# A change to a kernel

A Trainium2 kernel in raw Bass. Each change is traced through the code before it is run; then its result is given, and at the end why.

## The inputs

From the reference program:

~~~python
kernel_name = 'mk_xattn_ffn_d2_seqx_r8_34d2ea'
~~~

The reference program's inputs, by name, type and shape:

~~~text
x: float32 [4, 512, 128]
ctx_1024: float32 [4, 77, 128]
L0_xattn_w_q: float32 [128, 128]
L0_xattn_b_q: float32 [128]
L0_xattn_w_k: float32 [128, 128]
L0_xattn_b_k: float32 [128]
L0_xattn_w_v: float32 [128, 128]
L0_xattn_b_v: float32 [128]
L0_xattn_w_o: float32 [128, 128]
L0_xattn_b_o: float32 [128]
L0_ffn_w_gate: float32 [512, 128]
L0_ffn_w_up: float32 [512, 128]
L0_ffn_w_down: float32 [128, 512]
L1_xattn_Wq: float32 [128, 128]
L1_xattn_bq: float32 [128]
L1_xattn_Wk: float32 [128, 128]
L1_xattn_bk: float32 [128]
L1_xattn_Wv: float32 [128, 128]
L1_xattn_bv: float32 [128]
L1_xattn_Wo: float32 [128, 128]
L1_xattn_bo: float32 [128]
L1_ffn_W_fc: float32 [512, 128]
L1_ffn_b_fc: float32 [512]
L1_ffn_A_fc: float32 [16, 128]
L1_ffn_B_fc: float32 [512, 16]
L1_ffn_W_proj: float32 [128, 512]
L1_ffn_b_proj: float32 [128]
L1_ffn_A_proj: float32 [16, 512]
L1_ffn_B_proj: float32 [128, 16]
~~~

## The kernel

This version passes the check below. Parts that the changes do not touch are left out, as marked.

~~~python
from contextlib import ExitStack
import concourse.bass as bass
from concourse import mybir
F32 = mybir.dt.float32
BF16 = mybir.dt.bfloat16
ALU = mybir.AluOpType
ACT = mybir.ActivationFunctionType
X = mybir.AxisListType.X
RMAX = bass.bass_isa.ReduceOp.max
RADD = bass.bass_isa.ReduceOp.add
B, S, D = 4, 512, 128
CTX = 77
H = 16
DH = D // H
FF = 512
FC = FF // D
RANK = 16
P = 128
TILES = B * S // P
TPB = S // P
HC = 4
NCH = H // HC
SC = HC * CTX
HJ = H * CTX
VW = DH + 1
WC = -(-HJ // P)
WH = 3
TURN = 4
NT = -(-WC // TURN)
VB_W = WC * WH * VW + (H - WH) * VW
REP = 3 * CTX
ROW_PARTS = 3
ROUNDS = 4
LN_EPS = 1e-5
Q_EPS = 1e-5
LORA_SCALE = 2.0
ROUND = 12582912.0
TAKEN = -float(2 ** 120)
ISQ = float(DH) ** -0.5
def start(i):
    return min(i * P, HJ - P)
def first_head(i):
    return min(start(i) // CTX, H - WH)
def place(i):
    return (i - 1) % WC
PA = {}
PB = {}
PC = {}
ROW = {}
R16 = {}
def _lay(table, *parts):
    at = 0
    for name, width in parts:
        table[name] = (at, at + width)
        at += width
    return at
PA_W = _lay(PA, ("ident", P), ("hmask", H), ("bq0", 1), ("bk0", 1), ("bv0", 1), ("vmask", WC * WH), ("wq0", D), ("wk0", D), ("wv0", D), ("wv1", D), ("wo0", D),
            ("ctx", B * CTX))
PB_W = _lay(PB, ("gate", FF), ("up", FF), ("down", FF))
PC_W = _lay(PC, ("wq1", D), ("wk1", D), ("wo1", D), ("bq1", 1), ("bk1", 1), ("bv1", 1), ("bfc", FC), ("fc", FF),
            ("proj", FF))
ROW_W = _lay(ROW, ("bo0", D), ("bo1", D), ("bproj", D))
R16_W = _lay(R16, ("afc", D), ("bfcT", FF), ("aproj", FF), ("bprojT", D))
AT = {"L": 4, "A": 3, "E": 2, "F": 2, "D": 1, "Q": 1, "T": 0, "C": -1, "N": -2}
FIRST, LAST = -AT["A"], TILES + 1
LOOP = (4, 5)
LOOPS = (TILES - AT["L"] - LOOP[0]) // 2
def has(stage, c):
    if stage == "G":
        return c % 2 == 1 and 3 <= c <= LAST
    return 0 <= c + AT[stage] < TILES
class Step:
    def __init__(self, c, j=None):
        self.c, self.j = c, j
    def has(self, stage):
        return has(stage, self.c)
    def plus(self, fixed, per_pair):
        return fixed if self.j is None or per_pair == 0 else self.j * per_pair + fixed
    def done(self, tile, per_tile=1, more=0):
        return self.plus(per_tile * tile + more, 2 * per_tile)
    def loaded(self, tile):
        return self.plus(16 * (tile // 2 + 1), 16)
    def pairs(self, g, per_pair=1, more=0):
        return self.plus(per_pair * g + more, per_pair)
    def batch(self, tile):
        if self.j is None:
            return tile // TPB
        return (self.j + tile // 2) // (TPB // 2)
def standing_for(c):
    return LOOP[c % 2] if LOOP[0] <= c < LOOP[0] + 2 * LOOPS else c
SETUPS = [f"setup{i}" for i in range(7)]
ORDER = [key for i, c in enumerate(range(FIRST, LAST + 1)) for key in SETUPS[i:i + 1] + [c]]
VALUES = ["setup1", "setup3", "setup4", "setup5"]
KEYS = {"setup3": [(0, 1)], "setup4": [(1, 1)], "setup5": [(0, 2), (1, 2)], "setup6": [(0, 3), (1, 3)]}
class Bank:
    def __init__(self, tensors, full, out, setups, names):
        self.tensors, self.full, self.out = tensors, full, out
        self.fixed = {key: setups.get(key, []) for key in SETUPS}
        self.names = names
    def users(self, key):
        if key in self.fixed:
            return self.fixed[key]
        return [n for n in self.names if has(n[0].upper(), key)]
    def turn(self, step, name, back=0):
        key = step.c if not back else step.c - back
        if step.j is not None:
            assert self.users(key) == self.users(key + 2)
        before = sum(len(self.users(k)) for k in ORDER[:ORDER.index(key)])
        return before + self.users(key).index(name), sum(len(self.users(k)) for k in LOOP)
    def slot(self, step, name):
        n, per_pair = self.turn(step, name)
        assert step.j is None or per_pair % len(self.tensors) == 0
        return self.tensors[n % len(self.tensors)]
    def take(self, pe, step, name):
        n, per_pair = self.turn(step, name)
        n -= len(self.tensors) - 1
        if n > 0:
            pe.wait_ge(self.out, step.plus(n, per_pair))
        return self.slot(step, name)
    def see(self, eng, step, name):
        n, per_pair = self.turn(step, name)
        eng.wait_ge(self.full, step.plus(n + 1, per_pair))
        return self.slot(step, name)
    def landed(self, eng, step, name, back=0):
        n, per_pair = self.turn(step, name, back)
        eng.wait_ge(self.out, step.plus(n + 1, per_pair))
    def used(self, eng, step, name, back=0):
        n, per_pair = self.turn(step, name, back)
        eng.wait_ge(self.full, step.plus(n + 1, per_pair))
def build(nc, x, pa, pb, pc, rows, r16, out):
    with ExitStack() as ctx:
        def sb(name, shape, dt=F32):
            return ctx.enter_context(nc.sbuf_tensor(name, shape, dt))
        def sem(name):
            return ctx.enter_context(nc.semaphore(name))
        pa_s, pb_s, pc_s = sb("pa_s", [P, PA_W]), sb("pb_s", [P, PB_W]), sb("pc_s", [P, PC_W])
        row_s, r16_s = sb("row_s", [ROW_PARTS, ROW_W]), sb("r16_s", [RANK, R16_W])
        def part(name):
            for tensor, table in ((pa_s, PA), (pb_s, PB), (pc_s, PC), (r16_s, R16)):
                if name in table:
                    return tensor[:, table[name][0]:table[name][1]]
        def row(name):
            return row_bf[:, 1, ROW[name][0]:ROW[name][1]]
        ident = part("ident")
        ones = sb("ones", [ROW_PARTS, P], BF16)
        row_part = sb("row_part", [ROW_PARTS, ROW_PARTS, ROW_W], BF16)
        row_rest = sb("row_rest", [ROW_PARTS, 2, ROW_W])
        row_own = sb("row_own", [ROW_PARTS, ROW_PARTS, ROW_W], BF16)
        row_zero = sb("row_zero", [ROW_PARTS, ROW_W])
        row_bf = sb("row_bf", [ROW_PARTS, 2, ROW_W], BF16)
        eps, mhalf = sb("eps", [P, 1]), sb("mhalf", [P, 1])
        wsum = sb("wsum", [P, 8])
        wtot = sb("wtot", [P, 8])
        wscale = sb("wscale", [P, 8])
        wrec = sb("wrec", [P, 8])
        wcub = sb("wcub", [P, 2])
# ... lines 157 to 159 left out
        KT = [sb(f"KT{l}", [P, B * CTX]) for l in range(2)]
        KB = [sb(f"KB{l}", [P, B * HJ]) for l in range(2)]
        ctx3 = sb("ctx3", [P, B * REP])
        v_raw = sb("v_raw", [P, 2, WC * 2 * WH * DH])
        V = [sb(f"V{l}", [P, B * VB_W]) for l in range(2)]
        xin = sb("xin", [P, 2, D])
        stats = {k: sb(f"stats_{k}", [P, 2, 6]) for k in "afqn"}
        mv = {k: sb(f"mv_{k}", [P, 2, 2]) for k in "afqn"}
# ... lines 168 to 179 left out
        oT = {k: sb(f"oT_{k}", [P, P]) for k in "ec"}
        x1, x2, x2keep, x3 = (sb(n, [P, 2, D]) for n in ("x1", "x2", "x2keep", "x3"))
        amax = sb("amax", [P, 2, 4])
        actA = sb("actA", [P, 2])
# ... lines 184 to 186 left out
        hmax = sb("hmax", [P, 2, 4])
        hA, osc = sb("hA", [P, 2]), sb("osc", [P, 2])
        hq, hqT = sb("hq", [P, FF]), sb("hqT", [P, FF], BF16)
        s1 = [sb(f"s1_{i}", [P, HJ]) for i in range(2)]
# ... lines 191 to 196 left out
        mark = sb("mark", [1, 2])
        pa_in, pb_in, pc_in, row_in, r16_in = (sem(n) for n in ("pa_in", "pb_in", "pc_in", "row_in", "r16_in"))
        consts_set, kb_ready, ctx3_ready = sem("consts_set"), sem("kb_ready"), sem("ctx3_ready")
        kb_rest, v_copied, v_masked = sem("kb_rest"), sem("v_copied"), sem("v_masked")
        row_split = sem("row_split")
        w_summed, w_totalled, w_chain, w_ready = (sem(n) for n in ("w_summed", "w_totalled", "w_chain", "w_ready"))
        x_in, x2_kept = [sem("x_in_even"), sem("x_in_odd")], [sem("x2_kept_even"), sem("x2_kept_odd")]
# ... lines 204 to 215 left out
        banks = [ctx.enter_context(nc.psum_tensor(f"bank{i}", [P, 512], F32)) for i in range(8)]
        def bank(name, tensors, setups, names):
            return Bank(tensors, sem(f"{name}_full"), sem(f"{name}_out"), setups, names)
# ... lines 219 to 223 left out
        s = bank("s", banks[4:6], {"setup0": ["keys0"], "setup2": ["keys1"]}, [f"{k}_s{i}" for k in "aq" for i in range(NCH)])
        t = bank("t", banks[6:8], {setup: [f"v{b}"] for b, setup in enumerate(VALUES)},
                 [f"{k}_t{i}" for k in "ec" for i in range(NT)])
        setup0, setup2, setup5 = Step("setup0"), Step("setup2"), Step("setup5")
        def heads(ap, w=CTX):
            return ap.rearrange("p (h j) -> p h j", j=w)
        def values_of(layer):
            return V[layer][:, :].rearrange("p (b w) -> p b w", b=B)[:, :, 0:WC * WH * VW]\
                .rearrange("p b (k v) -> p b k v", v=VW)
        def all_steps(eng, step_, setup_):
            for i, c in enumerate(range(FIRST, LOOP[0])):
                if i < len(SETUPS):
                    setup_(SETUPS[i])
                step_(Step(c))
            with eng.Fori(0, LOOPS) as j:
                for c in LOOP:
                    step_(Step(c, j))
            for c in range(LOOP[0] + 2 * LOOPS, LAST + 1):
                step_(Step(c))
        block = ctx.enter_context(nc.Block())
        dve_counts = {}
        @block.vector
        def _(dve):
            dve.memset(ones[:, :], 1.0).then_inc(consts_set, 1)
            for l in range(2):
                dve.memset(V[l].rearrange("p (b w) -> p b w", b=B)[:, :, WC * WH * VW:], 0.0).then_inc(consts_set, 1)
            dve.memset(eps[:, :], LN_EPS).then_inc(consts_set, 1)
            dve.memset(mhalf[:, :], -0.5).then_inc(consts_set, 1)
            dve.memset(row_zero[:, :], 0.0).then_inc(consts_set, 1)
            class Own:
                def __init__(self, step):
                    self.sem, self.n = dve_step[step.c % 2], 0
                def out(self, ins):
                    self.n += 1
                    ins.then_inc(self.sem, 1)
                    return self.n
                def wait(self, n):
                    dve.wait_ge(self.sem, n)
            def ln_stats(own, step, k, src, tile):
                par = tile % 2
                if tile >= 2:
                    dve.wait_ge(ln[k]["normed"], step.done(tile - 1))
                n = own.out(dve.bn_stats(stats[k][:, par, :], src))
                own.wait(n)
                dve.bn_aggr(mv[k][:, par, :], stats[k][:, par, :]).then_inc(ln[k]["stats"], 1)
            def a_stats(own, step):
                a = step.c + AT["A"]
                dve.wait_ge(x_in[a % 2], step.loaded(a))
                ln_stats(own, step, "a", xin[:, a % 2, :], a)
            def a_max(own, step):
                a = step.c + AT["A"]
                s.landed(dve, step, f"a_s{NCH - 1}")
                dve.tensor_reduce(nmax[:, a % 2, :], heads(s0[:, :]), X, ALU.max, negate=True).then_inc(nmax_ready, 1)
            def recip(step, k):
                tile = step.c + AT[k.upper()]
                o.landed(dve, step, f"{k}_o")
                dve.reciprocal(rden[k][:, tile % 2, :], heads(osb[k][:, :], VW)[:, :, DH]).then_inc(rden_ready[k], 1)
            def f_stats(own, step):
                f = step.c + AT["F"]
                m.landed(dve, step, "e_out")
                ln_stats(own, step, "f", x1[:, f % 2, :], f)
            def f_scale(own, step):
                f = step.c + AT["F"]
                par = f % 2
                a_ = amax[:, par, :]
                dve.wait_ge(ln["f"]["centred"], step.done(f + 1))
                n = own.out(dve.tensor_reduce(a_[:, 0:1], cen["f"][:, par, :], X, ALU.max, apply_absolute_value=True))
                dve.wait_ge(ln["f"]["normed"], step.done(f + 1))
                own.wait(n)
                n = own.out(dve.tensor_tensor(a_[:, 1:2], a_[:, 0:1], rstd["f"][:, par:par + 1], ALU.mult))
                own.wait(n)
                n = own.out(dve.tensor_scalar(a_[:, 2:3], a_[:, 1:2], Q_EPS, 1.0 / 127.0, ALU.max, ALU.mult))
                own.wait(n)
                n = own.out(dve.reciprocal(a_[:, 3:4], a_[:, 2:3]))
                own.wait(n)
                dve.tensor_tensor(actA[:, par:par + 1], a_[:, 3:4], rstd["f"][:, par:par + 1], ALU.mult)\
                   .then_inc(actA_ready, 1)
            def d_hidden_scale(own, step):
                d = step.c + AT["D"]
                par = d % 2
                h_ = hmax[:, par, :]
                dve.wait_ge(hid_ready, step.done(d + 1))
                n = own.out(dve.tensor_reduce(h_[:, 0:1], hid[:, :], X, ALU.max, apply_absolute_value=True))
                dve.wait_ge(cub_ready, step.done(d + 1))
                own.wait(n)
                n = own.out(dve.tensor_tensor(h_[:, 1:2], h_[:, 0:1], cub[:, 2:3], ALU.mult))
                own.wait(n)
                n = own.out(dve.tensor_scalar(h_[:, 2:3], h_[:, 1:2], Q_EPS, 1.0 / 127.0, ALU.max, ALU.mult))
                own.wait(n)
                n = own.out(dve.reciprocal(h_[:, 3:4], h_[:, 2:3]))
                osc_made = own.out(dve.tensor_tensor(osc[:, par:par + 1], h_[:, 2:3], wscale[:, 2:3], ALU.mult))
                own.wait(n)
                dve.tensor_tensor(hA[:, par:par + 1], h_[:, 3:4], cub[:, 2:3], ALU.mult).then_inc(hA_ready, 1)
                return osc_made
            def d_residual(own, step, osc_made):
                d = step.c + AT["D"]
                par = d % 2
                product = u.see(dve, step, "d_down")
                if d >= 2:
                    dve.wait_ge(x2_kept[par], step.loaded(d - 2))
                    dve.wait_ge(ln["q"]["centred"], step.done(d - 1))
                own.wait(osc_made)
                dve.scalar_tensor_tensor(x2[:, par, :], product[:, 0:D], osc[:, par:par + 1], x1[:, par, :],
                                         ALU.mult, ALU.add).then_inc(u.out, 1)
                u.landed(dve, step, "d_down")
                ln_stats(own, step, "q", x2[:, par, :], d)
            def n_stats(own, step):
                n = step.c + AT["N"]
                m.landed(dve, step, "c_out", back=1)
                ln_stats(own, step, "n", x3[:, n % 2, :], n)
            def top_rounds(own, step):
                par = step.c % 2
                scores, marked = heads(s1[par][:, :]), heads(rest[par][:, :])
                for h0 in range(0, H, 8):
                    made = {}
                    for r in range(ROUNDS):
                        src = marked if r else scores
                        for h in range(h0, h0 + 8):
                            if r:
                                own.wait(made[h])
                            made[h] = own.out(dve.max(top[:, par, h, r, :], src[:, h, :]))
                            yield
                        for h in range(h0, h0 + 8):
                            own.wait(made[h])
                            ins = dve.match_replace(marked[:, h, :], top[:, par, h, r, :], src[:, h, :], TAKEN)
                            if r == ROUNDS - 1:
                                ins.then_inc(top_ready, 1)
                            else:
                                made[h] = own.out(ins)
                            yield
            def step_(step):
                c = step.c
                own = Own(step)
                if c >= FIRST + 2:
                    dve.wait_ge(dve_cleared, step.plus(c - FIRST - 1, 2))
                    dve.sem_inc(gate, 1)
                if step.has("T"):
                    s.landed(dve, step, f"q_s{NCH - 1}", back=1)
                    dve.sem_inc(gate, 1)
                    if c >= 2:
                        dve.wait_ge(mask_ready, step.done(c - 1))
                        dve.sem_inc(gate, 1)
                        dve.wait_ge(sm1_ready, step.done(c - 1))
                        dve.sem_inc(gate, 1)
                small, kept = [], {}
                parts = {
                    "A": {"a_stats": lambda: a_stats(own, step), "a_max": lambda: a_max(own, step)},
                    "E": {"e_recip": lambda: recip(step, "e")},
                    "F": {"f_stats": lambda: f_stats(own, step), "f_scale": lambda: f_scale(own, step)},
                    "D": {"d_hidden": lambda: kept.update(osc=d_hidden_scale(own, step)),
                          "d_residual": lambda: d_residual(own, step, kept["osc"])},
                    "C": {"c_recip": lambda: recip(step, "c")},
                    "N": {"n_stats": lambda: n_stats(own, step)},
                }
                for stage, group in parts.items():
                    if step.has(stage):
                        small += [(DUE[name], part_) for name, part_ in group.items()]
                small.sort(key=lambda due: due[0])
                if step.has("T"):
                    for n, _ in enumerate(top_rounds(own, step)):
                        while small and small[0][0] <= n:
                            small.pop(0)[1]()
                while small:
                    small.pop(0)[1]()
                dve.memset(mark[:, c % 2:c % 2 + 1], 0.0).then_inc(dve_over, 1)
                dve_counts[c] = own.n
            def block_keys(layer, b):
                dve.tensor_tensor(heads(KB[layer][:, b * HJ:(b + 1) * HJ]),
                                  KT[layer][:, b * CTX:(b + 1) * CTX].unsqueeze(1).to_broadcast([P, H, CTX]),
                                  part("hmask").unsqueeze(2).to_broadcast([P, H, CTX]), ALU.mult).then_inc(kb_ready, 1)
            def weight_scales():
                dve.wait_ge(pb_in, 16)
                for i, name in enumerate(("gate", "up", "down")):
                    dve.tensor_reduce(wsum[:, i:i + 1], part(name), X, ALU.add, apply_absolute_value=True)\
                       .then_inc(w_summed, 1)
                dve.wait_ge(pc_in, 16)
                for i, name in enumerate(("fc", "proj")):
                    dve.tensor_reduce(wsum[:, 3 + i:4 + i], part(name), X, ALU.max, apply_absolute_value=True)\
                       .then_inc(w_summed, 1)
                dve.wait_ge(w_totalled, 2)
                dve.tensor_scalar(wscale[:, 0:3], wtot[:, 0:3], 1.0 / (FF * D), Q_EPS, ALU.mult, ALU.max)\
                   .then_inc(w_chain, 1)
                dve.tensor_scalar(wscale[:, 3:5], wtot[:, 3:5], 1.0 / 127.0, None, ALU.mult).then_inc(w_chain, 1)
                dve.wait_ge(w_chain, 2)
                dve.reciprocal(wrec[:, 0:5], wscale[:, 0:5]).then_inc(w_chain, 1)
                dve.tensor_tensor(wcub[:, 0:1], wscale[:, 0:1], wscale[:, 0:1], ALU.mult).then_inc(w_chain, 1)
                dve.wait_ge(w_chain, 4)
                dve.tensor_tensor(wcub[:, 1:2], wcub[:, 0:1], wscale[:, 1:2], ALU.mult).then_inc(w_chain, 1)
                return 5
            def round_weights(chain):
                for i, (name, dst) in enumerate((("gate", gateQ), ("up", upQ), ("down", downQ))):
                    tmp = wtmp[:, i % 2, :]
                    if i == 2:
                        dve.wait_ge(w_ready, 1)
                    dve.tensor_scalar(tmp, part(name), wrec[:, i:i + 1], 1.0, ALU.mult, ALU.min).then_inc(w_chain, 1)
                    dve.wait_ge(w_chain, chain + 1)
                    dve.tensor_scalar(tmp, tmp, -1.0, ROUND, ALU.max, ALU.add).then_inc(w_chain, 1)
                    dve.wait_ge(w_chain, chain + 2)
                    dve.tensor_scalar(dst[:, :], tmp, -ROUND, None, ALU.add).then_inc(w_ready, 1)
                    chain += 2
                return chain
            def round_and_merge(chain):
                dve.wait_ge(w_ready, 3)
                for i, (name, where, user) in enumerate((("fc", g, "lora_fc"), ("proj", u, "lora_proj"))):
                    tmp = wtmp[:, i, :]
                    dve.tensor_scalar(tmp, part(name), wrec[:, 3 + i:4 + i], 127.0, ALU.mult, ALU.min)\
                       .then_inc(w_chain, 1)
                    dve.wait_ge(w_chain, chain + 1)
                    dve.tensor_scalar(tmp, tmp, -128.0, ROUND, ALU.max, ALU.add).then_inc(w_chain, 1)
                    dve.wait_ge(w_chain, chain + 2)
                    dve.tensor_scalar(tmp, tmp, -ROUND, wscale[:, 3 + i:4 + i], ALU.add, ALU.mult).then_inc(w_chain, 1)
                    chain += 3
                    product = where.see(dve, setup5, user)
                    dve.wait_ge(w_chain, chain)
                    dve.scalar_tensor_tensor((fcW, projW)[i][:, :], product[:, :], LORA_SCALE, tmp, ALU.mult, ALU.add)\
                       .then_inc(where.out, 1)
            def split_rows():
                n = 0
                whole = row_s[:, :]
                for i in range(ROW_PARTS):
                    part_ = row_part[:, i, :]
                    dve.tensor_tensor(part_, whole, row_zero[:, :], ALU.add).then_inc(row_split, 1)
                    n += 1
                    dve.wait_ge(row_split, n)
                    dve.tensor_tensor(row_own[:, i, :], part_,
                                       ident[0:ROW_PARTS, i:i + 1].to_broadcast([ROW_PARTS, ROW_W]), ALU.mult)\
                        .then_inc(row_split, 1)
                    n += 1
                    if i < ROW_PARTS - 1:
                        dve.tensor_tensor(row_rest[:, i, :], whole, part_, ALU.subtract)\
                            .then_inc(row_split, 1)
                        n += 1
                        whole = row_rest[:, i, :]
                        dve.wait_ge(row_split, n)
                dve.wait_ge(row_split, n)
                dve.tensor_tensor(row_bf[:, 0, :], row_own[:, 0, :], row_own[:, 1, :], ALU.add)\
                    .then_inc(row_split, 1)
                dve.wait_ge(row_split, n + 1)
                dve.tensor_tensor(row_bf[:, 1, :], row_bf[:, 0, :], row_own[:, 2, :], ALU.add)\
                    .then_inc(row_split, 1)
            def setup_(setup):
                if setup == "setup0":
                    dve.wait_ge(pa_in, 16)
                    s.landed(dve, setup0, "keys0")
                    block_keys(0, 0)
                if setup == "setup1":
                    dve.wait_ge(row_in, 16)
                    split_rows()
                    round_weights(weight_scales())
                if setup == "setup2":
                    s.landed(dve, setup2, "keys1")
                    block_keys(1, 0)
                if setup == "setup5":
                    round_and_merge(5 + 2 * 3)
            all_steps(dve, step_, setup_)
        @block.gpsimd
        def _(pool):
            def norm(step, k, src, tile, turn=None, back=1):
                par = tile % 2
                pool.wait_ge(ln[k]["stats"], step.done(tile + 1))
                if k == "f" and tile >= 2:
                    pool.wait_ge(yq_ready, step.done(tile - 1))
                pool.tensor_tensor(cen[k][:, par, :], src, mv[k][:, par, 0:1].to_broadcast([P, D]), ALU.subtract)\
                    .then_inc(ln[k]["centred"], 1)
                pool.tensor_tensor(ve[k][:, :], mv[k][:, par, 1:2], eps[:, :], ALU.add).then_inc(ln[k]["chain"], 1)
                if turn is None:
                    pool.wait_ge(ln[k]["chain"], step.done(tile + 1))
                    pool.tensor_tensor(rstd[k][:, par:par + 1], ve[k][:, :], mhalf[:, :], ALU.pow)\
                        .then_inc(ln[k]["normed"], 1)
                    return
                pool.wait_ge(ln[k]["chain"], step.done(tile, 2, 1))
                pool.tensor_tensor(rstd[k][:, par:par + 1], ve[k][:, :], mhalf[:, :], ALU.pow)\
                    .then_inc(ln[k]["chain"], 1)
                pool.wait_ge(ln[k]["centred"], step.done(tile + 1))
                if tile >= 1:
                    m.used(pool, step, turn, back=back)
                pool.wait_ge(ln[k]["chain"], step.done(tile, 2, 2))
                pool.tensor_tensor(xn[k][:, :], cen[k][:, par, :], rstd[k][:, par:par + 1].to_broadcast([P, D]),
                                   ALU.mult).then_inc(ln[k]["normed"], 1)
            def heads_out(step, k, tile):
                pool.wait_ge(rden_ready[k], step.done(tile + 1))
                if tile >= 1:
                    m.used(pool, step, f"{k}_oT", back=1)
                pool.tensor_tensor(heads(on[k][:, :], DH), heads(osb[k][:, :], VW)[:, :, 0:DH],
                                   rden[k][:, tile % 2, :].unsqueeze(2).to_broadcast([P, H, DH]), ALU.mult)\
                    .then_inc(on_ready[k], 1)
            def step_(step):
                a, e, f, q, p, n = (step.c + AT[k] for k in "AEFQCN")
                if step.has("A"):
                    norm(step, "a", xin[:, a % 2, :], a, "a_xT")
                if step.has("C"):
                    pool.wait_ge(top_ready, step.done(p + 1, H))
                    if p >= 1:
                        pool.wait_ge(e1_ready, step.done(p))
                    pool.tensor_tensor(heads(sm1[:, :]), heads(s1[p % 2][:, :]),
                                       top[:, p % 2, :, 0, 0:1].to_broadcast([P, H, CTX]), ALU.subtract)\
                        .then_inc(sm1_ready, 1)
                if step.has("N"):
                    norm(step, "n", x3[:, n % 2, :], n, "n_xT")
                if step.has("C"):
                    pool.wait_ge(e1_ready, step.done(p + 1))
                    pool.wait_ge(mask_ready, step.done(p + 1))
                    if p >= 1:
                        t.used(pool, step, f"c_t{NT - 1}", back=1)
                    pool.tensor_tensor(p1[:, :], e1[:, :], mask[:, :], ALU.mult).then_inc(p1_ready, 1)
                if step.has("E"):
                    heads_out(step, "e", e)
                if step.has("Q"):
                    norm(step, "q", x2[:, q % 2, :], q, "q_xT")
                if step.has("A"):
                    pool.wait_ge(nmax_ready, step.done(a + 1))
                    if a >= 1:
                        t.used(pool, step, f"e_t{NT - 1}")
                    pool.tensor_tensor(heads(e0[:, :]), heads(s0[:, :]),
                                       nmax[:, a % 2, :].unsqueeze(2).to_broadcast([P, H, CTX]), ALU.add)\
                        .then_inc(s0_shifted, 1)
                if step.has("F"):
                    norm(step, "f", x1[:, f % 2, :], f)
                if step.has("C"):
                    heads_out(step, "c", p)
                if step.has("F"):
                    pool.wait_ge(actA_ready, step.done(f + 1))
                    if f == 0:
                        pool.wait_ge(w_chain, 5)
                    if f >= 1:
                        pool.wait_ge(hA_ready, step.done(f))
                    scale = amax[:, f % 2, 2:3]
                    pool.tensor_tensor(cub[:, 0:1], scale, scale, ALU.mult).then_inc(cub_chain, 1)
                    pool.tensor_tensor(cub[:, 1:2], scale, wcub[:, 1:2], ALU.mult).then_inc(cub_chain, 1)
                    pool.wait_ge(cub_chain, step.done(f + 1, 2))
                    pool.tensor_tensor(cub[:, 2:3], cub[:, 0:1], cub[:, 1:2], ALU.mult).then_inc(cub_ready, 1)
                    g.landed(pool, step, "f_g")
                    u.landed(pool, step, "f_u")
                    pool.tensor_tensor(prod[:, :], relu_g[:, :], up_s[:, :], ALU.mult).then_inc(prod_ready, 1)
                    if f >= 1:
                        pool.wait_ge(hq_ready, step.done(f))
                    pool.wait_ge(prod_ready, step.done(f + 1))
                    pool.tensor_tensor(hid[:, :], prod[:, :], relu_g[:, :], ALU.mult).then_inc(hid_ready, 1)
            def block_keys(layer, b):
                pool.tensor_tensor(heads(KB[layer][:, b * HJ:(b + 1) * HJ]),
                                   KT[layer][:, b * CTX:(b + 1) * CTX].unsqueeze(1).to_broadcast([P, H, CTX]),
                                   part("hmask").unsqueeze(2).to_broadcast([P, H, CTX]), ALU.mult).then_inc(kb_rest, 1)
            def setup_(setup):
                if setup == "setup0":
                    pool.wait_ge(consts_set, 6)
                    pool.wait_ge(pa_in, 16)
                if setup == "setup1":
                    pool.wait_ge(w_summed, 5)
                    pool.partition_all_reduce(wtot[:, 0:3], wsum[:, 0:3], P, RADD).then_inc(w_totalled, 1)
                    pool.partition_all_reduce(wtot[:, 3:5], wsum[:, 3:5], P, RMAX).then_inc(w_totalled, 1)
                if setup == "setup3":
                    s.landed(pool, setup2, "keys1")
                for layer, b in KEYS.get(setup, []):
                    block_keys(layer, b)
                for b, when in enumerate(VALUES):
                    if when == setup:
                        pool.wait_ge(v_copied, b + 1)
                        raw = v_raw[:, b % 2, :].rearrange("p (i l k d) -> p l i k d", l=2, k=WH, d=DH)
                        for layer in range(2):
                            pool.tensor_tensor(
                                values_of(layer)[:, b, :, :].rearrange("p (i k) v -> p i k v", k=WH)[:, :, :, 0:DH],
                                raw[:, layer, :, :, :],
                                part("vmask").rearrange("p (i k) -> p i k", k=WH).unsqueeze(3)
                                .to_broadcast([P, WC, WH, DH]), ALU.mult).then_inc(v_masked, 1)
            all_steps(pool, step_, setup_)
        @block.scalar
        def _(act):
            def step_(step):
                c = step.c
                a, e, f, d, q, p, n = (c + AT[k] for k in "AEFDQCN")
                def out(where, name, dst, fn=ACT.Copy, width=P, **kw):
                    product = where.see(act, step, name)
                    act.activation(dst, product[0:dst.shape[0], 0:width], fn, **kw).then_inc(where.out, 1)
                def scores_out(k, i, dst):
                    out(s, f"{k}_s{i}", dst[:, i * SC:(i + 1) * SC], width=SC, scale=ISQ)
                def gelu_out(where, name, half):
                    product = where.see(act, step, name)
                    for k in range(2 * half, 2 * half + 2):
                        ins = act.activation(hT[:, k, :], product[:, k % 2 * 2 * P:(k % 2 + 1) * 2 * P], ACT.Gelu,
                                             bias=part("bfc")[:, k:k + 1])
                    ins.then_inc(where.out, 1)
                def weights_out(k, i):
                    end = min((i + 1) * TURN, WC)
                    out(t, f"{k}_t{i}", pT[k][:, i * TURN * P:end * P], width=(end - i * TURN) * P)
                def heads_out(k, tile):
                    if tile >= 1:
                        act.wait_ge(on_ready[k], step.done(tile))
                        act.sem_inc(gate, 1)
                    out(o, f"{k}_o", osb[k][:, :], width=H * VW)
# ... lines 613 to 654 left out
                if step.has("E"):
                    if e >= 2:
                        u.landed(act, step, "d_down", back=1)
                        act.sem_inc(gate, 1)
                    out(m, "e_out", x1[:, e % 2, :])
                if step.has("G"):
                    gelu_out(g, "g_h0", 0)
# ... lines 662 to 708 left out
                if step.has("C"):
                    out(m, "c_out", x3[:, p % 2, :])
            def keys_out(layer, setup, bias):
                keys = s.see(act, setup, f"keys{layer}")
                act.activation(KT[layer][:, :], keys[:, 0:B * CTX], ACT.Identity, bias=bias).then_inc(s.out, 1)
            def setup_(setup):
                if setup == "setup0":
                    act.wait_ge(pa_in, 16)
                    keys_out(0, setup0, part("bk0"))
                    act.activation(ctx3[:, :].rearrange("p (b r j) -> p b r j", r=3, j=CTX),
                                   part("ctx").rearrange("p (b j) -> p b j", j=CTX).unsqueeze(2)
                                   .to_broadcast([P, B, 3, CTX]), ACT.Copy).then_inc(ctx3_ready, 1)
                    for layer in range(2):
                        act.activation(values_of(layer)[:, :, :, DH],
                                       part("vmask").unsqueeze(1).to_broadcast([P, B, WC * WH]), ACT.Copy)\
                           .then_inc(ctx3_ready, 1)
                if setup == "setup2":
                    keys_out(1, setup2, part("bk1"))
                for b, when in enumerate(VALUES):
                    if when == setup:
                        product = t.see(act, Step(setup), f"v{b}")
                        if b >= 2:
                            act.wait_ge(v_masked, 2 * (b - 1))
                        act.activation(v_raw[:, b % 2, :], product[:, 0:WC * 2 * WH * DH], ACT.Copy).then_inc(t.out, 1)
                        t.landed(act, Step(setup), f"v{b}")
                        act.sem_inc(v_copied, 1)
            all_steps(act, step_, setup_)
        @block.tensor
        def _(pe):
            def keys(layer, setup):
                dst = s.take(pe, setup, f"keys{layer}")
                pe.matmul(dst[:, 0:B * CTX], part(f"wk{layer}"), part("ctx"), start=True, stop=True).then_inc(s.full, 1)
            def values(b, setup):
                dst = t.take(pe, setup, f"v{b}")
                both = pa_s[:, PA["wv0"][0]:PA["wv1"][1]].rearrange("p (l d) -> p l d", l=2)
                for i in range(WC):
                    at = place(i) * 2 * WH * DH
                    tokens = b * REP + start(i) % CTX
                    ins = pe.matmul(dst[:, at:at + 2 * WH * DH], ctx3[:, tokens:tokens + P],
                                    both[:, :, first_head(i) * DH:(first_head(i) + WH) * DH], start=True, stop=True)
                ins.then_inc(t.full, 1)
            def transpose(step, name, src):
                dst = m.take(pe, step, name)
                pe.transpose(dst[:, 0:P], src, ident).then_inc(m.full, 1)
            def project(step, name, k, w):
                dst = m.take(pe, step, name)
                m.landed(pe, step, f"{name[0]}_xT")
                pe.matmul(dst[:, 0:P], part(w), xT[k][:, :], start=True, stop=True).then_inc(m.full, 1)
            def scores(step, k, layer, tile, i):
                dst = s.take(pe, step, f"{k}_s{i}")
                keys = KB[layer][:, bass.ds(step.batch(tile) * HJ + i * SC, SC)]
                pe.matmul(dst[:, 0:SC], qT[k][:, :], keys, start=True, stop=True).then_inc(s.full, 1)
            def turn_weights(step, k, i, src):
                dst = t.take(pe, step, f"{k}_t{i}")
                for n in range(i * TURN, min((i + 1) * TURN, WC)):
                    ins = pe.transpose(dst[:, n % TURN * P:(n % TURN + 1) * P], src[:, start(n):start(n) + P], ident)
                ins.then_inc(t.full, 1)
            def weigh(step, k, layer, tile, i):
                b = step.batch(tile)
                if i == 0 and k == "e" and step.j is None and tile in (0, TPB):
                    pe.wait_ge(v_masked, 2 if tile == 0 else 4)
                dst = o.take(pe, step, f"{k}_o") if i == 0 else o.slot(step, f"{k}_o")
                t.landed(pe, step, f"{k}_t{i}")
                for n in range(i * TURN, min((i + 1) * TURN, WC)):
                    heads_ = (first_head(n), first_head(n) + WH) if n else (0, H)
                    ins = pe.matmul(dst[:, heads_[0] * VW:heads_[1] * VW], pT[k][:, n * P:(n + 1) * P],
                                    V[layer][:, bass.ds(b * VB_W + place(n) * WH * VW, (heads_[1] - heads_[0]) * VW)],
# ... lines 776 to 778 left out
            def residual(step, name, k, w, bias, x):
                dst = m.take(pe, step, name)[:, 0:D]
                pe.matmul(dst, oT[k][:, :], part(w), start=True, stop=False)
                pe.matmul(dst, ones[:, :], row(bias), start=False, stop=False)
                pe.matmul(dst, ident, x, start=False, stop=True).then_inc(m.full, 1)
            def hidden(step, where, name, half):
                dst = where.take(pe, step, name)
                for k in range(2 * half, 2 * half + 2):
                    ins = pe.matmul(dst[:, k % 2 * 2 * P:(k % 2 + 1) * 2 * P], fcW[:, k * P:(k + 1) * P],
                                    x4T[:, :, :].rearrange("p i t -> p (i t)"), start=True, stop=True)
                ins.then_inc(where.full, 1)
            def step_(step):
# ... lines 791 to 804 left out
                if step.has("D"):
                    pe.wait_ge(hq_ready, step.done(d + 1))
                    dst = g.take(pe, step, "d_hT")
                    for k in range(FC):
                        ins = pe.transpose(dst[:, k * P:(k + 1) * P], hq[:, k * P:(k + 1) * P], ident)
                    ins.then_inc(g.full, 1)
                if step.has("A"):
# ... lines 812 to 843 left out
                if step.has("E"):
                    if e == 0:
                        pe.wait_ge(row_split, 3 * ROW_PARTS + 1)
                    residual(step, "e_out", "e", "wo0", "bo0", xin[:, e % 2, :])
                if step.has("G"):
                    hidden(step, u, "g_h1", 1)
# ... lines 850 to 885 left out
                if step.has("G"):
                    g.landed(pe, step, "g_h0")
                    dst = u.take(pe, step, "g_out")
                    for i in range(2):
# ... lines 890 to 892 left out
                        pe.matmul(dst[:, i * D:(i + 1) * D], ones[:, :], row("bproj"), start=False, stop=False)
                        ins = pe.matmul(dst[:, i * D:(i + 1) * D], ident, x3[:, i, :], start=False, stop=True)
                    ins.then_inc(u.full, 1)
                if step.has("C"):
# ... lines 897 to 901 left out
            def setup_(setup):
                if setup == "setup0":
                    pe.wait_ge(pa_in, 16)
                    pe.wait_ge(consts_set, 1)
                    keys(0, setup0)
                if setup == "setup1":
                    pe.wait_ge(ctx3_ready, 3)
                if setup == "setup2":
                    pe.wait_ge(pc_in, 16)
                    keys(1, setup2)
                for b, when in enumerate(VALUES):
                    if when == setup:
                        values(b, Step(setup))
                if setup == "setup5":
                    pe.wait_ge(r16_in, 16)
                    pe.matmul(g.take(pe, setup5, "lora_fc")[:, :], part("afc"), part("bfcT"), start=True, stop=True)\
                      .then_inc(g.full, 1)
                    dst = u.take(pe, setup5, "lora_proj")
                    for k in range(FC):
                        ins = pe.matmul(dst[:, k * D:(k + 1) * D], part("aproj")[:, k * P:(k + 1) * P], part("bprojT"),
                                        start=True, stop=True)
                    ins.then_inc(u.full, 1)
            all_steps(pe, step_, setup_)
        @block.sync
        def _(sp):
            x_t = x.rearrange("(t p) d -> t p d", p=P)
            out_g = out.rearrange("(g i p) d -> g p i d", i=2, p=P)
            def step_(step):
                c = step.c
                if c >= FIRST + 1:
                    sp.wait_ge(dve_over, step.plus(c - FIRST, 2))
                    sp.sem_inc(gate, 1)
                    sp.wait_ge(dve_step[(c - 1) % 2], dve_counts[standing_for(c - 1)])
                    sp.sem_inc(gate, 1)
                    sp.sem_clear(dve_step[(c - 1) % 2])
                    sp.sem_inc(dve_cleared, 1)
                if step.has("T"):
                    u.landed(sp, step, "d_down", back=1)
                    if c >= 2:
                        sp.sem_inc(gate, 1)
                        m.used(sp, step, "c_out", back=1)
                    sp.dma_start(x2keep[:, c % 2, :], x2[:, c % 2, :]).then_inc(x2_kept[c % 2], 16)
                if step.has("L"):
                    tile = c + AT["L"]
                    if tile >= 2:
                        m.used(sp, step, "e_out")
                    sp.dma_start(xin[:, tile % 2, :], x_t[step.plus(tile, 2)]).then_inc(x_in[tile % 2], 16)
                if step.has("G"):
                    gg = (c - 3) // 2
                    u.landed(sp, step, "g_out")
                    sp.dma_start(out_g[step.pairs(gg, 1)], y[:, :, :]).then_inc(y_stored, 16)
            sp.dma_start(xin[:, 0, :], x_t[0]).then_inc(x_in[0], 16)
            sp.dma_start(pa_s[:, :], pa).then_inc(pa_in, 16)
            sp.dma_start(row_s[:, :], rows).then_inc(row_in, 16)
            def setup_(setup):
                if setup == "setup1":
                    sp.dma_start(pb_s[:, :], pb).then_inc(pb_in, 16)
                    sp.dma_start(pc_s[:, :], pc).then_inc(pc_in, 16)
                    sp.dma_start(r16_s[:, :], r16).then_inc(r16_in, 16)
            all_steps(sp, step_, setup_)
            sp.wait_ge(y_stored, 16 * (TILES // 2))
DUE = {"a_stats": 0, "d_hidden": 2, "n_stats": 12, "d_residual": 33, "e_recip": 38,
       "a_max": 50, "f_stats": 66, "f_scale": 76, "c_recip": 94}
def kernel(x, ctx_1024, **w):
# ... lines 966 to 970 left out
    def col(v):
        return v.reshape(-1, P).T
    def chunked(v):
        return v.T.reshape(FC, P, D).transpose(1, 0, 2).reshape(P, FF)
    dt = x.dtype
    ident = np.eye(P, dtype=dt)
# ... lines 977 to 997 left out
    args = [nc.dram_tensor(k, v.shape, mybir.dt.from_np(v.dtype), kind="ExternalInput").ap() for k, v in arrays.items()]
    out = nc.dram_tensor("out_y", (B * S, D), F32, kind="ExternalOutput").ap()
# ... lines 1000 to 1003 left out
~~~

## The check

Each version is built for the chip and then run in the instruction-level simulator with its race detector on. The run must end, and the outputs must be finite and agree with the reference within bounds. A version can fail by a data race, a semaphore race, a deadlock, NaN or inf, wrong values, a read of memory that it has not written, or a refusal by the build. The simulator fills memory that was never written with NaN and refuses most reads of bytes that still belong to an earlier tile.

## Change 1, to the kernel above

~~~diff
--- before.py
+++ after.py
@@ -264,12 +264,13 @@
                 if tile >= 2:
                     dve.wait_ge(ln[k]["normed"], step.done(tile - 1))
                 n = own.out(dve.bn_stats(stats[k][:, par, :], src))
+                yield
                 own.wait(n)
                 dve.bn_aggr(mv[k][:, par, :], stats[k][:, par, :]).then_inc(ln[k]["stats"], 1)
             def a_stats(own, step):
                 a = step.c + AT["A"]
                 dve.wait_ge(x_in[a % 2], step.loaded(a))
-                ln_stats(own, step, "a", xin[:, a % 2, :], a)
+                yield from ln_stats(own, step, "a", xin[:, a % 2, :], a)
             def a_max(own, step):
                 a = step.c + AT["A"]
                 s.landed(dve, step, f"a_s{NCH - 1}")
@@ -281,7 +282,7 @@
             def f_stats(own, step):
                 f = step.c + AT["F"]
                 m.landed(dve, step, "e_out")
-                ln_stats(own, step, "f", x1[:, f % 2, :], f)
+                yield from ln_stats(own, step, "f", x1[:, f % 2, :], f)
             def f_scale(own, step):
                 f = step.c + AT["F"]
                 par = f % 2
@@ -289,48 +290,56 @@
                 dve.wait_ge(ln["f"]["centred"], step.done(f + 1))
                 n = own.out(dve.tensor_reduce(a_[:, 0:1], cen["f"][:, par, :], X, ALU.max, apply_absolute_value=True))
                 dve.wait_ge(ln["f"]["normed"], step.done(f + 1))
+                yield
                 own.wait(n)
                 n = own.out(dve.tensor_tensor(a_[:, 1:2], a_[:, 0:1], rstd["f"][:, par:par + 1], ALU.mult))
+                yield
                 own.wait(n)
                 n = own.out(dve.tensor_scalar(a_[:, 2:3], a_[:, 1:2], Q_EPS, 1.0 / 127.0, ALU.max, ALU.mult))
+                yield
                 own.wait(n)
                 n = own.out(dve.reciprocal(a_[:, 3:4], a_[:, 2:3]))
+                yield
                 own.wait(n)
                 dve.tensor_tensor(actA[:, par:par + 1], a_[:, 3:4], rstd["f"][:, par:par + 1], ALU.mult)\
                    .then_inc(actA_ready, 1)
-            def d_hidden_scale(own, step):
+            def d_hidden_scale(own, step, kept):
                 d = step.c + AT["D"]
                 par = d % 2
                 h_ = hmax[:, par, :]
                 dve.wait_ge(hid_ready, step.done(d + 1))
                 n = own.out(dve.tensor_reduce(h_[:, 0:1], hid[:, :], X, ALU.max, apply_absolute_value=True))
                 dve.wait_ge(cub_ready, step.done(d + 1))
+                yield
                 own.wait(n)
                 n = own.out(dve.tensor_tensor(h_[:, 1:2], h_[:, 0:1], cub[:, 2:3], ALU.mult))
+                yield
                 own.wait(n)
                 n = own.out(dve.tensor_scalar(h_[:, 2:3], h_[:, 1:2], Q_EPS, 1.0 / 127.0, ALU.max, ALU.mult))
+                yield
                 own.wait(n)
                 n = own.out(dve.reciprocal(h_[:, 3:4], h_[:, 2:3]))
-                osc_made = own.out(dve.tensor_tensor(osc[:, par:par + 1], h_[:, 2:3], wscale[:, 2:3], ALU.mult))
+                kept["osc"] = own.out(dve.tensor_tensor(osc[:, par:par + 1], h_[:, 2:3], wscale[:, 2:3], ALU.mult))
+                yield
                 own.wait(n)
                 dve.tensor_tensor(hA[:, par:par + 1], h_[:, 3:4], cub[:, 2:3], ALU.mult).then_inc(hA_ready, 1)
-                return osc_made
-            def d_residual(own, step, osc_made):
+            def d_residual(own, step, kept):
                 d = step.c + AT["D"]
                 par = d % 2
                 product = u.see(dve, step, "d_down")
                 if d >= 2:
                     dve.wait_ge(x2_kept[par], step.loaded(d - 2))
                     dve.wait_ge(ln["q"]["centred"], step.done(d - 1))
-                own.wait(osc_made)
+                own.wait(kept["osc"])
                 dve.scalar_tensor_tensor(x2[:, par, :], product[:, 0:D], osc[:, par:par + 1], x1[:, par, :],
                                          ALU.mult, ALU.add).then_inc(u.out, 1)
+                yield
                 u.landed(dve, step, "d_down")
-                ln_stats(own, step, "q", x2[:, par, :], d)
+                yield from ln_stats(own, step, "q", x2[:, par, :], d)
             def n_stats(own, step):
                 n = step.c + AT["N"]
                 m.landed(dve, step, "c_out", back=1)
-                ln_stats(own, step, "n", x3[:, n % 2, :], n)
+                yield from ln_stats(own, step, "n", x3[:, n % 2, :], n)
             def top_rounds(own, step):
                 par = step.c % 2
                 scores, marked = heads(s1[par][:, :]), heads(rest[par][:, :])
@@ -351,6 +360,31 @@
                             else:
                                 made[h] = own.out(ins)
                             yield
+            def split_rows():
+                dve.wait_ge(row_in, 16)
+                n = 0
+                whole = row_s[:, :]
+                for i in range(ROW_PARTS):
+                    part_ = row_part[:, i, :]
+                    dve.tensor_tensor(part_, whole, row_zero[:, :], ALU.add).then_inc(row_split, 1)
+                    n += 1
+                    dve.wait_ge(row_split, n)
+                    dve.tensor_tensor(row_own[:, i, :], part_,
+                                       ident[0:ROW_PARTS, i:i + 1].to_broadcast([ROW_PARTS, ROW_W]), ALU.mult)\
+                        .then_inc(row_split, 1)
+                    n += 1
+                    if i < ROW_PARTS - 1:
+                        dve.tensor_tensor(row_rest[:, i, :], whole, part_, ALU.subtract)\
+                            .then_inc(row_split, 1)
+                        n += 1
+                        whole = row_rest[:, i, :]
+                        dve.wait_ge(row_split, n)
+                dve.wait_ge(row_split, n)
+                dve.tensor_tensor(row_bf[:, 0, :], row_own[:, 0, :], row_own[:, 1, :], ALU.add)\
+                    .then_inc(row_split, 1)
+                dve.wait_ge(row_split, n + 1)
+                dve.tensor_tensor(row_bf[:, 1, :], row_bf[:, 0, :], row_own[:, 2, :], ALU.add)\
+                    .then_inc(row_split, 1)
             def step_(step):
                 c = step.c
                 own = Own(step)
@@ -370,21 +404,28 @@
                     "A": {"a_stats": lambda: a_stats(own, step), "a_max": lambda: a_max(own, step)},
                     "E": {"e_recip": lambda: recip(step, "e")},
                     "F": {"f_stats": lambda: f_stats(own, step), "f_scale": lambda: f_scale(own, step)},
-                    "D": {"d_hidden": lambda: kept.update(osc=d_hidden_scale(own, step)),
-                          "d_residual": lambda: d_residual(own, step, kept["osc"])},
+                    "D": {"d_hidden": lambda: d_hidden_scale(own, step, kept),
+                          "d_residual": lambda: d_residual(own, step, kept)},
                     "C": {"c_recip": lambda: recip(step, "c")},
                     "N": {"n_stats": lambda: n_stats(own, step)},
                 }
                 for stage, group in parts.items():
                     if step.has(stage):
                         small += [(DUE[name], part_) for name, part_ in group.items()]
+                if c == FIRST:
+                    small.append((DUE["a_stats"] + 1, split_rows))
                 small.sort(key=lambda due: due[0])
-                if step.has("T"):
-                    for n, _ in enumerate(top_rounds(own, step)):
-                        while small and small[0][0] <= n:
-                            small.pop(0)[1]()
-                while small:
-                    small.pop(0)[1]()
+                begun = []
+                for n, _ in enumerate(top_rounds(own, step) if step.has("T") else ()):
+                    if begun and next(begun[0], "done") == "done":
+                        begun.pop(0)
+                    while small and small[0][0] <= n:
+                        work = small.pop(0)[1]()
+                        if work is not None and (begun or next(work, "done") != "done"):
+                            begun.append(work)
+                for work in begun + [part_() for _, part_ in small]:
+                    for _ in work or ():
+                        pass
                 dve.memset(mark[:, c % 2:c % 2 + 1], 0.0).then_inc(dve_over, 1)
                 dve_counts[c] = own.n
             def block_keys(layer, b):
@@ -437,38 +478,12 @@
                     dve.wait_ge(w_chain, chain)
                     dve.scalar_tensor_tensor((fcW, projW)[i][:, :], product[:, :], LORA_SCALE, tmp, ALU.mult, ALU.add)\
                        .then_inc(where.out, 1)
-            def split_rows():
-                n = 0
-                whole = row_s[:, :]
-                for i in range(ROW_PARTS):
-                    part_ = row_part[:, i, :]
-                    dve.tensor_tensor(part_, whole, row_zero[:, :], ALU.add).then_inc(row_split, 1)
-                    n += 1
-                    dve.wait_ge(row_split, n)
-                    dve.tensor_tensor(row_own[:, i, :], part_,
-                                       ident[0:ROW_PARTS, i:i + 1].to_broadcast([ROW_PARTS, ROW_W]), ALU.mult)\
-                        .then_inc(row_split, 1)
-                    n += 1
-                    if i < ROW_PARTS - 1:
-                        dve.tensor_tensor(row_rest[:, i, :], whole, part_, ALU.subtract)\
-                            .then_inc(row_split, 1)
-                        n += 1
-                        whole = row_rest[:, i, :]
-                        dve.wait_ge(row_split, n)
-                dve.wait_ge(row_split, n)
-                dve.tensor_tensor(row_bf[:, 0, :], row_own[:, 0, :], row_own[:, 1, :], ALU.add)\
-                    .then_inc(row_split, 1)
-                dve.wait_ge(row_split, n + 1)
-                dve.tensor_tensor(row_bf[:, 1, :], row_bf[:, 0, :], row_own[:, 2, :], ALU.add)\
-                    .then_inc(row_split, 1)
             def setup_(setup):
                 if setup == "setup0":
                     dve.wait_ge(pa_in, 16)
                     s.landed(dve, setup0, "keys0")
                     block_keys(0, 0)
                 if setup == "setup1":
-                    dve.wait_ge(row_in, 16)
-                    split_rows()
                     round_weights(weight_scales())
                 if setup == "setup2":
                     s.landed(dve, setup2, "keys1")
~~~

### Trace

**Step 1. The diff, hunk by hunk.**
- `ln_stats` gains a `yield` between `bn_stats` and `own.wait(n)`. It touches `stats[k]`, `mv[k]`, `ln[k]["stats"]`.
- `a_stats`, `f_stats`, `n_stats` become generators through `yield from`.
- `f_scale` gains four yields: `amax`, `actA`, `actA_ready`.
- `d_hidden_scale` gains four yields and writes `kept["osc"]`: `hmax`, `osc`, `hA`.
- `d_residual` reads `kept["osc"]` when run and yields after the `x2` write.
- `split_rows` moves above `step_`, and takes `dve.wait_ge(row_in, 16)` with it.
- In `step_`, at `c == FIRST`, `split_rows` joins `small` with key `DUE["a_stats"] + 1`. The dispatch loop is rewritten around `begun`.
- `setup1` loses the `row_in` wait and the `split_rows()` call.

`a_max`, `recip` and `split_rows` hold no `yield`, so they stay plain functions.

**Step 2. The moved `split_rows`.** Is anything it reads unready at its new place? `all_steps` calls `setup_("setup0")` before `step_(Step(-3))`, and setup0 on the vector queue waits `pa_in >= 16`, which covers `ident`. `row_in` is waited inside the function. `row_zero` is memset on the same queue with `consts_set`. That read follows six memsets, then a wait on `keys0` and a `block_keys` instruction, and the vector page reports that one intervening vector op removes the stale read. The old place had the same block before it, plus more. The increments are 2 per part, plus 1 for each of two rests, plus 2: 6 + 2 + 2 = 10. The tensor engine's `pe.wait_ge(row_split, 3 * ROW_PARTS + 1)` asks for 10. The counts agree.

**Step 3. Which values the `own.wait` calls take.** `n` is local to each generator, and `own` counts every increment of the step's semaphore. If match or max instructions are emitted between a yield and its `own.wait(n)`, the counter passes `n` only after the earlier instructions on the same in-order queue. The count stays the right one, since `n` is taken at emission. `kept["osc"]` is set in the body of `d_hidden`. `begun` advances only `begun[0]`, and a generator is not started while another is in `begun`, so `d_hidden` finishes before `d_residual` starts. That part closes.

**Step 4. The new dispatch when `T` is absent.** `has("T", c)` needs 0 <= c < 16, with `TILES` = 4 * 512 / 128 = 16. For c = -3, -2, -1, 16 and 17 the `for n, _` loop runs over `()`, `begun` stays empty, and all work is left to
`for work in begun + [part_() for _, part_ in small]:`.
The question is in what order this emits. Python builds the whole list before the first trip of the outer loop. Calling a generator function runs none of its body; calling a plain function runs it at once. So every plain part is emitted while the list is built, and every generator part is emitted afterwards, whatever the `DUE` order says.

**Step 5. First trip, c = FIRST = -3.** `has("A", -3)`: a = -3 + 3 = 0, true. E gives -1, F gives -1, D gives -2, C and N are negative: all false. So `small`, sorted, is `a_stats` (0), `split_rows` (1), `a_max` (50). Building the list does this:
- `a_stats(own, step)` returns an unstarted generator, with no instruction emitted.
- `split_rows()` emits its ten instructions and returns None.
- `a_max(own, step)` emits `s.landed(dve, step, "a_s3")` and then the `tensor_reduce` into `nmax`.

Only then does the outer loop drain the `a_stats` generator, emitting the `x_in` wait, `bn_stats` and `bn_aggr`. The vector queue therefore holds the wait on the scores of tile 0 ahead of the statistics of tile 0.

**Step 6. The value that wait needs.** For bank `s`, `ORDER` starts setup0, -3, setup1, -2, setup2. Users before -3: `keys0`, one. At -3 the names starting with a are `a_s0` to `a_s3` (`q_s` needs Q, c + 1 = -2, false). `a_s3` is turn 1 + 3 = 4, so the wait is `s.out >= 5`. `keys0` gives 1. The other four come from `scores_out` on the scalar engine, each after `s.full`, which `scores` on the tensor engine raises. `keys1` belongs to setup2, which every queue reaches only after step -3, so it cannot supply the count.

**Step 7. Can the four scores appear without the statistics?** On the gpsimd queue, `norm(step, "a", ...)` at c = -3 begins with `pool.wait_ge(ln["a"]["stats"], step.done(1))`, that is 1. `done(1)` = 1 * 1 + 0 = 1. Its only increment is `bn_aggr(...).then_inc(ln[k]["stats"], 1)` in `ln_stats`, which now stands behind the `s.out >= 5` wait. Without it `xn["a"]` is not written and `ln["a"]["normed"]` does not rise. The tensor engine's calls for A lie in left-out lines 791 to 804 and 812 to 843; `project` shows that it multiplies `xT[k]` after `{name[0]}_xT` has landed, and `scores` multiplies `qT[k]`. The transpose named `a_xT` is of the normalised tile, as the `turn` argument "a_xT" guarding reuse of `xn` in `norm` shows. So `a_s0` depends on `xn["a"]`, which depends on the statistics.

The cycle: the vector queue waits for `a_s3` to leave the bank; that needs the scores; they need `xn`; that needs `bn_aggr`, behind the wait on the same vector queue. The PSUM page calls that queue strict FIFO, so nothing passes the wait.

**Step 8. Did the old code have this order?** Formerly `small.pop(0)[1]()` ran each part wholly at its turn, so `a_stats` was emitted before `a_max`. The fault is new.

**Step 9. The remaining non-T steps, briefly.** At c = -2 the same inversion puts `a_max` for tile 1 (and `e_recip`) ahead of `a_stats` for tile 1. At c = 16, N (n = 14) and C (p = 15) hold, so `c_recip` would precede `n_stats`; on gpsimd `norm(step, "n", ...)` stands before the `p1` product that leads to `c_o`, which is a second cycle, never reached. Within T steps `top_rounds` yields 2 * 4 * 16 = 128 times and the largest `DUE` is 94. There `a_stats` is started at n = 0 and drained by n = 1, long before `a_max` at 50, so those steps show no such inversion.

**Step 10. Weighing.** Operands and shapes are unchanged, so a build refusal on operand rules is not expected. The moved `split_rows` closes. The inversion at c = -3 is certain on every schedule, because it is fixed in the emitted queue order, and it is met in the first step, before any output is stored. The left-out tensor lines could only weaken this if the scores did not depend on the normalised tile, and the printed helpers show that they do. The forecast is that the run stops with the vector, gpsimd, tensor and scalar queues waiting on each other.

Verdict before the run: it deadlocks (chance of passing: 3 in 100).

### Result

The version failed with a data race.

~~~text
RaceCondition: Single-core race (core 0)
READ(row_zero) without proper synchronization with prior op WRITE(row_zero) which is DVE instruction #6, but this READ is only synchronized with DVE instructions through #1.
Prior Instruction I-57 : DVE Memset out=[dt.float32@row_zero_set:[[384, 3], [1, 384]]] mode=Const constant=0  update:S[consts_set]++1
Current Instruction I-62 : DVE TensorTensor wait:S[row_in]>=16 out=[dt.bfloat16@row_part_set:[[1152, 3], [1, 384]]] in=[dt.float32@row_s_set:[[384, 3], [1, 384]], dt.float32@row_zero_set:[[384, 3], [1, 384]]] op=AluOpType.add  update:S[row_split]++1
Prior Instruction Traceback:
  File
~~~

## Trying a fix

The message, cut at its traceback, has the first `split_rows` add (I-62) waiting only `row_in >= 16` while it reads `row_zero`, written by DVE #6. The synchronization through #1 comes from `keys0`: the tensor queue waits `consts_set >= 1`. At its old place `split_rows` followed `a_max`, whose `a_s3` wait led back through `norm` to the gpsimd wait `consts_set >= 6`. The list built in the last loop at c = -3 calls `split_rows()` before that chain; an intervening vector op is no semaphore order. The six memsets make 6, so a direct wait for 6 inside `split_rows` holds wherever it is called. The same list emits `a_max` before the generator `a_stats`, the cycle of steps 5 to 7; parts must be called and drained one by one.

~~~diff
--- before.py
+++ after.py
@@ -362,4 +362,5 @@
                             yield
             def split_rows():
+                dve.wait_ge(consts_set, 6)
                 dve.wait_ge(row_in, 16)
                 n = 0
@@ -424,6 +425,9 @@
                         if work is not None and (begun or next(work, "done") != "done"):
                             begun.append(work)
-                for work in begun + [part_() for _, part_ in small]:
-                    for _ in work or ():
+                for work in begun:
+                    for _ in work:
+                        pass
+                for _, part_ in small:
+                    for _ in part_() or ():
                         pass
                 dve.memset(mark[:, c % 2:c % 2 + 1], 0.0).then_inc(dve_over, 1)
~~~

The wait for 6 counts every printed increment of `consts_set`, all earlier on the same queue, so it orders the `row_zero` read and cannot block. Calling each remaining part only at its turn restores `a_stats`, `split_rows`, `a_max` at c = -3 and the `DUE` order in the other steps without T. No tensor or semaphore is added. The risk left is the interleaved `own` counts in T steps, where existing max and match instructions already use the same pattern, so a pass is likely. Chance of passing: 90 in 100.

The patched version passed the check.

The pass confirms that both hunks together clear the race and that the run ends; it tests neither hunk alone and was not on a chip. The cause's "led back through `norm`" rests partly on left-out lines 812 to 843. An earlier cover in the queue is printed: `own.wait(n)` in `a_stats`. With `DUE` order back, the patch cures the fault, and its wait for 6 is redundant order. T steps keep their interleaving; nothing of the change is given up.

## Why change 1 failed

The rule is the race detector's: order in the vector queue does not cover a read, a wait or an explicit drain must reach the write. Before the change the first such wait in the vector queue was in `a_stats`: its `own.wait(n)`, n = 1, waits for `bn_stats`, which comes after all six memsets. For the race itself likely only the checker objects, since `block_keys` stands between. The inverted order of `a_max` and `a_stats` would hang a chip by the code (not run).

The trace in hindsight. Step 2 went wrong. It closed the `row_zero` read with "one intervening vector op removes the stale read", a measurement on silicon, though the check includes a race detector that asks for a wait. It also said "The old place had the same block before it, plus more" without asking what the "more" did: it held the `own.wait(n)` of `a_stats`. Following `s.landed(dve, setup0, "keys0")` back to `pe.wait_ge(consts_set, 1)` would have shown that one memset of six is covered.

Steps 4 and 5 found the line that inverts the order, and Step 5 even put the `split_rows` instructions ahead of those of `a_stats`; it followed only `a_max`. The cycle of Steps 5 to 7 rests on its reading of the left-out tensor lines, but the race comes earlier in the vector queue and was reported first. Step 10's "The moved `split_rows` closes" is therefore false. The patched version has neither that cycle nor the one of Step 9 at c = 16, since parts now run in `DUE` order.

To carry over. When a change moves a vector read or turns its neighbours into generators, list which earlier wait covered each write that it reads, and check that this wait, or another that reaches the same write, is still emitted first; an intervening op does not satisfy the race detector.
